# A change to a kernel

A Trainium2 kernel in Tile. Each change is traced through the code before it is run; then its result is given, and at the end why.

## The inputs

The reference program's inputs, by name, type and shape:

~~~text
x: float32 [4, 512, 512]
ctx_1024: float32 [4, 512, 256]
L0_xattn_Wq: float32 [128, 256]
L0_xattn_bq: float32 [128]
L0_xattn_Wk: float32 [128, 256]
L0_xattn_bk: float32 [128]
L0_ffn_ln1_w: float32 [512]
L0_ffn_ln2_w: float32 [512]
L0_ffn_wq: float32 [512, 2048]
L0_ffn_wk: float32 [512, 2048]
L0_ffn_wv: float32 [512, 2048]
L0_ffn_wo: float32 [2048, 512]
L0_ffn_gate_w: float32 [16, 512]
L0_ffn_eg_w: float32 [16, 352, 512]
L0_ffn_eu_w: float32 [16, 352, 512]
L0_ffn_ed_w: float32 [16, 512, 352]
L0_ffn_sg_w: float32 [704, 512]
L0_ffn_su_w: float32 [704, 512]
L0_ffn_sd_w: float32 [512, 704]
~~~

## The kernel

This version passes the check below. Parts that the changes do not touch are left out, as marked.

~~~python
import math
from contextlib import ExitStack
import concourse.bass as bass
import concourse.tile as tile
from concourse import mybir
from concourse.masks import make_identity
from concourse._compat import with_exitstack
F16 = mybir.dt.float16
F32 = mybir.dt.float32
I32 = mybir.dt.int32
U32 = mybir.dt.uint32
AF = mybir.ActivationFunctionType
ALU = mybir.AluOpType
AX = mybir.AxisListType
P = 128
B, S, D = 4, 512, 512
T = B * S
C = D // P
NT = S // P
CC = 256 // P
H, HD = 16, 128
G = 8
HG = H // G
GW = HG * HD
E, K, I = 16, 6, 352
SI = 704
G2 = 2 * I
IP = 3 * P
SR = SI - 5 * P
LB = T // P
CAP = 832
STEPS, DC = (3, 10), 32
CAPS = [CAP - DC * sum(r >= s for s in STEPS) for r in range(E)]
OFFS = [1 + sum(CAPS[:r]) for r in range(E + 1)]
FB = min(CAPS) // P
CUT = FB // 2 * P
CW = CAP - CUT
HB = 64
ON = 60
ROWS = E * T + 1
WS = 256.0
HS = 16.0
VS = 64.0
PS = 4096.0
GS = 8.0
LAG = 1
MLAG = 2
PSC = 1.0 / (HS * WS)
@with_exitstack
def xattn_moe_block_kernel(ctx: ExitStack, tc: tile.TileContext, x, xT, ctxT, wqkx, bqk, ln1, ln2,
                           wqk, wv, wo, gate, ew0, ew1, ed, sgu, sd, out, stop=None):
    nc = tc.nc
    const = ctx.enter_context(tc.tile_pool(name="const", bufs=1))
    hpool = ctx.enter_context(tc.tile_pool(name="hpool", bufs=4))
    dram = ctx.enter_context(tc.tile_pool(name="dram", bufs=1, space=bass.MemoryType.DRAM))
    psum = ctx.enter_context(tc.tile_pool(name="psum", bufs=1, space=bass.MemoryType.PSUM))
    NB = dict(a=3, s=3, w=2)
    def bank(tag, name):
        return psum.tile([P, 512], F32, tag=tag, name=name, bufs=NB[tag])
    pin = tc.keep_in_program_order
    def split(hi, lo, src, scale):
        return (nc.scalar.activation(hi, src, AF.Copy, scale=scale),
                nc.vector.scalar_tensor_tensor(lo, src, scale, hi, ALU.mult, ALU.subtract))
    def split1(hi, lo, src, eng=nc.vector):
        return (nc.scalar.activation(hi, src, AF.Copy),
                eng.tensor_tensor(lo, src, hi, ALU.subtract))
    def mm3(o, terms, start=True, stop=True, hold=None):
        n = len(terms)
        for j, (lh, ll, rh, rl) in enumerate(terms):
            ins = nc.tensor.matmul(o, lh, rh, start=start and j == 0, stop=False)
            if hold and j == 0:
                after(ins, hold)
            nc.tensor.matmul(o, lh, rl, start=False, stop=False)
            ins = nc.tensor.matmul(o, ll, rh, start=False, stop=stop and j == n - 1)
        return ins
    def flip(o, i):
        return nc.sync.dma_start_transpose(out=o, in_=i)
    def after(ins, first):
        tc.add_manual_dep(ins.ins, first.ins.name,
                          mybir.DependencyInfo(mybir.DependencyClass.NoSync, mybir.DependencyReason.DATA),
                          reason="order on the queue")
    mhalf = const.tile([P, NT], F32, name="mhalf")
    nc.vector.memset(mhalf, -0.5)
    def rsqrt(o, v, eps):
        n = o.shape[1]
        nc.vector.tensor_scalar(o, v, eps, None, ALU.add)
        return nc.gpsimd.tensor_tensor(o, o, mhalf[:, :n], ALU.pow)
    ident = const.tile([P, P], F32, name="ident")
    make_identity(nc, ident)
    tri = const.tile([P, P], F32, name="tri")
# ... lines 91 to 93 left out
    causal = const.tile([P, S], F32, name="causal")
    nc.vector.memset(causal, 0.0)
    nc.vector.tensor_scalar(causal[:, S - P:], tri, -1e9, None, ALU.mult)
    su = const.tile([P, P], F16, name="su")
    nc.vector.tensor_copy(su, tri)
    onesm = const.tile([P, P], F16, name="onesm")
    nc.vector.memset(onesm, 1.0)
    ioi = const.tile([P, E], I32, name="ioi")
    nc.gpsimd.iota(ioi, pattern=[[1, E]], base=0, channel_multiplier=0)
    ioe = const.tile([P, E], F32, name="ioe")
    nc.vector.tensor_copy(ioe, ioi)
    kp1 = const.tile([P, K], F32, name="kp1")
    nc.vector.tensor_scalar(kp1, ioe[:, :K], 1.0, None, ALU.add)
    ebase = const.tile([P, E], F32, name="ebase")
    nc.vector.tensor_scalar(ebase, ioe, float(T), 1.0, ALU.mult, ALU.add)
    iopi = const.tile([P, 1], I32, name="iopi")
    nc.gpsimd.iota(iopi, pattern=[[0, 1]], base=0, channel_multiplier=1)
    iop = const.tile([P, 1], F32, name="iop")
    nc.vector.tensor_copy(iop, iopi)
    hid_d = [dram.tile([P, NT, D], F32, name=f"hid_d{b}") for b in range(B)]
    x1_d = [dram.tile([P, NT, D], F32, name=f"x1_d{b}") for b in range(B)]
    wqk_d = [dram.tile([P, 2048], F16, name=f"wqk_d{h}") for h in range(H)]
    wv_d = [dram.tile([P, 8 * GW], F16, name=f"wv_d{g}") for g in range(G)]
    wo_d = [dram.tile([P, 2 * HG * D], F16, name=f"wo_d{g}") for g in range(G)]
    xs_d = dram.tile([ROWS, 2 * D], F16, name="xs_d")
    r_d = [dram.tile([P, NT, D], F32, name=f"r_d{b}") for b in range(B)]
    y_d = dram.tile([OFFS[E], D], F32, name="y_d")
    yo_d = dram.tile([ROWS, D], F32, name="yo_d")
    cw = const.tile([P, B * NT, K], F32, name="cw")
    tid = const.tile([P, B * NT, K], F32, name="tid")
    slot = const.tile([P, B * NT, K], F32, name="slot")
    slotu = const.tile([P, B * NT, K], U32, name="slotu")
    macc = const.tile([P, E], F16, tag="macc", name="macc0", bufs=3)
    nc.vector.memset(macc, 0.0)
    scat = []
    zz = {}
# ... lines 130 to 132 left out
    rp = rctx.enter_context(tc.tile_pool(name="rp", bufs=1, reuse_waits="tile"))
    h2ps = {}
    bctx = ctx.enter_context(ExitStack())
    def bpool(name, bufs=2, stack=None):
        return (stack or bctx).enter_context(tc.tile_pool(name=name, bufs=bufs, reuse_waits="tile"))
    actx = ctx.enter_context(ExitStack())
    ap_ = actx.enter_context(tc.tile_pool(name="ap", bufs=1, side="right", reuse_waits="tile"))
    at_ = actx.enter_context(tc.tile_pool(name="at", bufs=2, side="right", reuse_waits="tile"))
    asm = actx.enter_context(tc.tile_pool(name="asm", bufs=4, side="right", reuse_waits="tile"))
# ... lines 142 to 149 left out
    def feed(b):
        return nc.gpsimd if b > 1 else nc.sync
    def ctx_load(b):
        t = stg.tile([P, 1024], F32, tag="st", name="ct32").rearrange("p (c s) -> p c s", c=CC)
        feed(b).dma_start(t, ctxT[b])
        return t
    zero = causal[:, :S // 2].bitcast(F16)
    def warm(n, first=None):
        ps = bank("w", "warm")
        for _ in range(n):
            ins = nc.tensor.matmul(ps, onesm, zero, start=True, stop=True)
            if first:
                after(ins, first)
    warm(10)
    ct0 = ctx_load(0)
    wx32 = at_.tile([P, 2 * CC * P], F32, tag="f", name="wx32")
    nc.sync.dma_start(wx32, wqkx.rearrange("p a c d -> p (a c d)"))
    wxp = ap_.tile([P, 2, 2 * CC * P], F16, name="wxp")
    split(wxp[:, 0], wxp[:, 1], wx32, WS)
    bx = ap_.tile([P, 2], F32, name="bx")
    nc.sync.dma_start(bx, bqk)
    ln1b = ap_.tile([P, D], F32, name="ln1b")
    early_st, x2s = {}, {}
    def xattn(b):
        ct32 = ctx_load(b) if b else ct0
        def turned(j):
            t = (stg if b else wg).tile([P, 1024], F32, tag="st" if b else "wo", name="xT32")
            feed(b).dma_start(t, xT[b, j])
            return t
        if b == 0:
            xT32 = [turned(j) for j in range(2)]
        xt = (ap_ if b else x2p).tile([P, NT, D], F32, tag="xt" if b else "x2", name=f"xt{b}")
        feed(b).dma_start(xt, x[b].rearrange("(t p) d -> p t d", p=P))
        if b == 0:
            nc.sync.dma_start(ln1b, ln1.partition_broadcast(P))
            for nm, src in (("wqk0", wqk[0]), ("wv0", wv[0])):
                t = vp.tile([P, NT, 2, GW], F16, tag="vt", name=f"{nm}_st")
                early_st[nm] = t.rearrange("p t a d -> p (t a d)").bitcast(F32)
                nc.sync.dma_start(early_st[nm], src)
        ctp = ap_.tile([P, 2, CC, S], F16, tag="lnp", name="ctp")
        for j, ins in enumerate(split(ctp[:, 0], ctp[:, 1], ct32, HS)):
            if b == 1:
                after(ins, zz["calm"][j])
        spare = dict(pm=[(he, "pe3"), (xp, "h2"), (he, "pe3"), (xp, "x1t")],
                     pn=[(hq, "qk0"), (hq, "qk1"), (he, "pn3"), (rp, "h2p")], hh=[(he, "pn3"), (rp, "h2p")])
        spare.update(hu=spare["pm"], qf=spare["pm"])
        used = {}
        def tmp(nm, dt):
            n = 1024 if dt is F16 else S
            if b:
                return at_.tile([P, n], dt, tag="h" if dt is F16 else "f", name=nm)
            i = used[nm] = used.get(nm, -1) + 1
            pool, tag = spare[nm][i % len(spare[nm])]
            return pool.tile([P, n], dt, tag=tag, name=nm, bufs={"h2": 1, "x1t": 1, "h2p": 4}.get(tag))
        def pair(t):
            return t, t[:, :S], t[:, S:]
        def wide(nm):
            return (ap_ if b else ht).tile([P, 2 * C, S], F16, tag=nm if b else "pt", name=f"{nm}{b}")
        lnp = None if b else wide("lnp")
        ptp = wide("ptp")
        rs = asm.tile([P, NT], F32, name="rs4", bufs=2)
        nb = asm.tile([P, NT], F32, name="nb4", bufs=2)
        def stats():
            mv = asm.tile([P, NT, 2], F32, name="mvs", bufs=2)
            for m in range(NT):
                st = asm.tile([P, 6], F32, name="st")
                ins = nc.vector.bn_stats(st, xt[:, m, :])
                if b < 2:
                    after(ins, zz["hh", 0] if b else zz["sm", 0][1])
                nc.vector.bn_aggr(mv[:, m, :], st)
            ins = nc.vector.tensor_scalar(rs, mv[:, :, 1], 1e-5, PS * PS, ALU.add, ALU.mult)
# ... lines 221 to 226 left out
        def center(t):
            nc.gpsimd.tensor_scalar(xt[:, t, :], xt[:, t, :], nb[:, t:t + 1], None, ALU.add)
        def turn(j, t):
            hi, lo = (lnp[:, o + 2 * j:o + 2 * j + 2, :].rearrange("p c s -> p (c s)") for o in (0, C))
            ins = nc.scalar.activation(hi, t, AF.Copy)
            if b == 0:
                after(ins, zz["qf"])
            nc.gpsimd.tensor_tensor(lo, t, hi, ALU.subtract)
        qk = []
        for a in range(2):
            ps = bank("a", f"xq{b}_{a}")
            w0 = [a * CC * P + c * P for c in range(CC)]
            zz["xq"] = mm3(ps, [(wxp[:, 0, w0[c]:w0[c] + P], wxp[:, 1, w0[c]:w0[c] + P],
                      ctp[:, 0, c, :], ctp[:, 1, c, :]) for c in range(CC)],
                hold=zz["xm", 0, 3] if b == 1 and a >= 1 else None)
            t = ap_.tile([P, 2, S], F16, name=f"xqk{a}")
            qf = tmp("qf", F32)
            nc.scalar.activation(t[:, 0], ps, AF.Identity, bias=bx[:, a:a + 1], scale=PSC)
            zz["qf"] = nc.scalar.activation(qf, ps, AF.Identity, bias=bx[:, a:a + 1], scale=PSC)
            nc.vector.tensor_tensor(t[:, 1], qf, t[:, 0], ALU.subtract)
            qk.append(t)
        if b == 0:
            warm(8, zz["xq"])
# ... lines 250 to 254 left out
        for m in range(NT):
# ... lines 256 to 265 left out
            ps = bank("s", f"en{b}_{m}")
            last = mm3(ps, [(qk[0][:, 0, ml], qk[0][:, 1, ml], qk[1][:, 0], qk[1][:, 1])])
            nm = asm.tile([P, 1], F32, name="nm")
            ins = nc.vector.tensor_reduce(nm, ps, AX.X, ALU.max, negate=True)
            if b == 1:
                after(ins, zz["hh", 0])
            pm = tmp("pm", F32)
            sm = asm.tile([P, 1], F32, name="sm")
            nc.scalar.activation(pm, ps, AF.Exp, bias=nm, accum_out=sm)
            rc = asm.tile([P, 1], F32, name="rc")
            nc.vector.reciprocal(rc, sm)
            nc.vector.tensor_scalar(rc, rc, PS, None, ALU.mult)
            pn, hi, lo = pair(tmp("pn", F16))
            zz["sm", b] = split(hi, lo, pm, rc)
            zz["ptp", b] = flip(ptp[:, :, ml], pn)
            yield
        if b == 0:
            stats()
            after(nc.vector.tensor_scalar(ln1b, ln1b, HS, None, ALU.mult), zz["calm"][1])
            for t in range(NT):
                center(t)
            warm(22, last)
        if b < 2:
            x2s[b] = x2p.tile([P, NT, D], F32, tag="x2", name="x2")
        hT[b] = hpool.tile([P, 2 * C, S], F16, tag="hT", name=f"hT{b}")
        for t in range(NT):
            ps = bank("w", f"xm{b}_{t}")
            tl = slice(t * P, (t + 1) * P)
            xv = xt[:, t, :]
            zz["xm", b, t] = mm3(ps, [(lnp[:, c, tl], lnp[:, C + c, tl], ptp[:, c], ptp[:, C + c]) for c in range(C)])
            nc.vector.scalar_tensor_tensor(xv, ps, rs[:, t:t + 1], xv, ALU.mult, ALU.add)
            q = nc.gpsimd if b else nc.sync
            q.dma_start(x1_d[b][:, t, :], xv)
            st = asm.tile([P, 6], F32, name="st")
            nc.vector.bn_stats(st, xv)
            mv = asm.tile([P, 2], F32, name="mv")
            nc.vector.bn_aggr(mv, st)
            r2 = asm.tile([P, 2], F32, name="r2")
            nc.vector.tensor_scalar(r2[:, 0:1], mv[:, 1:2], 1e-5, None, ALU.add)
            nc.vector.tensor_scalar(r2[:, 1:2], mv[:, 1:2], 1.0 + 1e-6, 1e-11, ALU.mult, ALU.add)
            nc.gpsimd.tensor_tensor(r2, r2, mhalf[:, :2], ALU.pow)
            hu = tmp("hu", F32)
            nc.vector.scalar_tensor_tensor(hu, xv, mv[:, 0:1], ln1b, ALU.subtract, ALU.mult)
            yield
            nb = asm.tile([P, 1], F32, name="nb")
            nc.vector.scalar_tensor_tensor(nb, mv[:, 0:1], -1.0, r2[:, 0:1], ALU.mult, ALU.mult)
            hd = x2s[b][:, t] if b < 2 else tmp("hd", F32)
            nc.gpsimd.tensor_scalar(hd, xv, r2[:, 0:1], nb, ALU.mult, ALU.add)
            if b >= 2:
                q.dma_start(hid_d[b][:, t, :], hd)
            if stop == "A":
                nc.sync.dma_start(out[b, tl], hd)
            yield
            hh, hi, lo = pair(tmp("hh", F16))
            zz["hh", b] = split(hi, lo, hu, r2[:, 1:2])[1]
            zz["hT", b] = flip(hT[b][:, :, tl], hh)
            yield
    if stop == "A":
        for b in range(B):
            for _ in xattn(b):
                pass
        return
    bg = [xattn(b) for b in range(B)]
    def step(b, n=1):
        for _ in range(n):
            next(bg[b], None)
    step(0, 99)
    ln2b = const.tile([P, D], F32, name="ln2b")
    nc.sync.dma_start(ln2b, ln2.partition_broadcast(P))
    after(nc.vector.tensor_scalar(ln2b, ln2b, HS, None, ALU.mult), zz["calm"][1])
    zrow = xp.tile([1, D], F32, tag="x1t", name="zrow", bufs=1)
    nc.vector.memset(zrow, 0.0)
    nc.gpsimd.dma_start(y_d[0:1, :], zrow)
    nc.gpsimd.dma_start(yo_d[0:1, :], zrow)
    g32 = const.tile([P, C * E], F32, name="g32")
    nc.sync.dma_start(g32, gate)
    gtp = const.tile([P, 2, C, E], F16, name="gtp")
    gtf = gtp.rearrange("p a c e -> p a (c e)")
    for j, ins in enumerate(split(gtf[:, 0], gtf[:, 1], g32, WS)):
        after(ins, zz["calm"][j])
    step(1, 1 + 2 * NT)
    shx = {}
    def shared_pool():
        actx.close()
        sp = ctx.enter_context(tc.tile_pool(name="sp", bufs=1, side="right", reuse_waits="tile"))
        shx["p"] = ctx.enter_context(tc.tile_pool(name="ac0", bufs=1, side="right", reuse_waits="tile"))
        shw = shx["w"] = sp.tile([P, 2, C * 2 * SI], F16, name="shw")
        sdw = shx["d"] = sp.tile([P, 2, 6 * D], F16, name="sdw")
        for j in range(0, C * 2 * SI, 1024):
            pieces.append((shw[:, :, j:min(j + 1024, C * 2 * SI)], sgu[:, j:min(j + 1024, C * 2 * SI)]))
        for j in range(0, 6 * D, 1024):
            pieces.append((sdw[:, :, j:j + 1024], sd[:, j:j + 1024]))
    held, partner, seen, soon = {}, {}, set(), {}
    def wqk_of(b, h, behind=None):
        return fetch(b, h // HG, wp, "wqk", 1024, wqk[h], wqk_d[h], f"wqk{h}", behind)
    def wv_of(b, g, behind=None):
        return fetch(b, g, wg, "wv", C * GW, wv[g], wv_d[g], f"wv{g}", behind)
    def wo_of(b, g, behind=None):
        return fetch(b, g, wg, "wo", HG * D, wo[g], wo_d[g], f"wo{g}", behind)
    def fetch(b, g, pool, tag, n, src, scr, nm, behind=None):
        if behind and (nm not in seen or nm in soon):
            return
        if held.get(nm, (None,))[0] == (b, g):
            return None if behind else held.pop(nm)[1]
        w = soon.pop(nm, None)
        if w is None:
            w = pool.tile([P, 2, n], F16, tag=tag, name=f"{nm}_{b}")
            if nm in seen:
                ins = nc.scalar.dma_start(w.rearrange("p a n -> p (a n)"), scr)
                if behind:
                    after(ins, behind)
        if behind:
            soon[nm] = w
            return
        if (b, g) in partner:
            held[nm] = partner[b, g], w
        if nm in seen:
            return w
        seen.add(nm)
        first = nm in early_st
        if first:
            st_ = early_st[nm]
        else:
            st_ = stg.tile([P, 1024], F32, tag="st", name=f"{nm}_st")
            q = nc.sync if nm == "wqk1" else nc.gpsimd
            ins = q.dma_start(st_[:, :n], src)
            if nm == "wqk1":
                after(ins, zz["hT", 0])
        for j, ins in enumerate(split(w[:, 0], w[:, 1], st_[:, :n], WS)):
            if first:
                after(ins, zz["nb"] if j else zz["calm"][0])
        ins = (nc.sync if nm == "wqk0" else nc.gpsimd).dma_start(scr, w.rearrange("p a n -> p (a n)"))
        if nm != "wqk0":
            zz["pad"] = ins
        if nm == "wqk0":
            after(ins, zz["ptp", 0])
        return w
    pieces = []
    loaded = []
    def shared_weights():
        if loaded:
            dst, st_ = loaded.pop()
            for ins in split(dst[:, 0], dst[:, 1], st_, WS):
                pin(ins)
            if not pieces:
                nc.vector.tensor_copy(dst[SR:, 0, D:], dst[:SR, 1, D:])
        if pieces:
            dst, src = pieces.pop(0)
            n = src.shape[1]
            st_ = stg.tile([P, 1024], F32, tag="st", name="shst")[:, :n]
            pin(nc.gpsimd.dma_start(st_, src))
            loaded.append((dst, st_))
    mark = const.tile([1, 1], F16, name="mark")
    def pace(src):
        ins = nc.gpsimd.tensor_copy(mark, src)
        if "rrs" in zz:
            after(ins, zz["rrs"])
        for s in scats:
            after(ins, s)
        scats[:] = [ins]
    def scatter(n):
        while scat and n:
            tt, k = scat.pop(0)
            ins = nc.gpsimd.indirect_dma_start(
                out=xs_d, out_offset=bass.IndirectOffsetOnAxis(ap=slotu[:, tt, k:k + 1], axis=0),
                in_=h2ps[tt], in_offset=None)
            tc.declare_no_dep(ins.ins, group="scat", reason="the slots differ")
            tc.add_to_no_dep_group("scat", ins.ins)
            if scats:
                after(ins, scats[0])
            scats.append(ins)
            n -= 1
    scats = []
    def pad_rows(e):
        r = e * T + CAP + 1 - 3 * HB
        dst = xs_d[r:r + 3 * HB, :].rearrange("r d -> (r d)").rearrange("(p a n) -> p a n", p=P, a=2)
        src = causal[:, :S - P].bitcast(F16).unsqueeze(1).to_broadcast([P, 2, 2 * (S - P)])
        after(nc.gpsimd.dma_start(dst, src), zz["pad"])
    def route1(b, x2):
        ms = bsm.tile([P, NT], F32, name="rms")
        for t in range(NT):
            sq = (he.tile([P, D], F16, tag="pe1", name="rsq") if b == B - 1 else
                  xp.tile([P, D], F16, tag="h2", name="rsq", bufs=1))
            nc.scalar.activation(sq, x2[:, t, :], AF.Square, scale=1.0 / math.sqrt(D),
                                 accum_out=ms[:, t:t + 1])
        rr = bsm.tile([P, NT], F32, name="rrs")
        zz["rrs"] = rsqrt(rr, ms, 1e-6)
        h2T[b] = hpool.tile([P, 2 * C, S], F16, tag="hT", name=f"h2T{b}")
        for t in range(NT):
            tt = b * NT + t
            tl = slice(t * P, (t + 1) * P)
            h2 = (he.tile([P, D], F32, tag="pe3", name="h2") if b == B - 1 else
                  xp.tile([P, D], F32, tag="h2", name="h2", bufs=1))
            nc.vector.scalar_tensor_tensor(h2, x2[:, t, :], rr[:, t:t + 1], ln2b, ALU.mult, ALU.mult)
            h2p = h2ps[tt] = rp.tile([P, 2 * D], F16, tag="h2p", name="h2p", bufs=4)
            split1(h2p[:, :D], h2p[:, D:], h2, nc.vector if b == B - 1 else nc.gpsimd)
            zz["flip"] = flip(h2T[b][:, :, tl], h2p)
            if b < B - 1:
                rest.append((b, t, x2))
        if b == B - 1:
            pace(h2p[0:1, D:D + 1])
            for t, x1t in enumerate(x1s):
                after(nc.gpsimd.tensor_tensor(x1t, x1t, x2[:, t, :], ALU.add), scats[0])
                nc.gpsimd.dma_start(r_d[b][:, t, :], x1t)
    x1s = []
    def last_residual(b):
        for t, (pool, tag) in enumerate([(he, "pn3"), (he, "pn3"), (xp, "x1t"), (xp, "h2")]):
            x1t = pool.tile([P, D], F32, tag=tag, name="x1t", **({} if pool is he else dict(bufs=1)))
            nc.gpsimd.dma_start(x1t, x1_d[b][:, t, :])
            x1s.append(x1t)
    rest = []
    def rest_step():
        if rest:
            b, t, x2 = rest.pop(0)
            x1t = xp.tile([P, D], F32, tag="x1t", name="x1t", bufs=1)
            ins = nc.gpsimd.dma_start(x1t, x1_d[b][:, t, :])
            for s in scats[-1:]:
                after(ins, s)
            nc.gpsimd.tensor_tensor(x1t, x1t, x2[:, t, :], ALU.add)
            nc.gpsimd.dma_start(r_d[b][:, t, :], x1t)
    def route2(b):
        lg = bank("s", f"lg{b}")
        for t in range(NT):
            tl = slice(t * P, (t + 1) * P)
            n = 0
            for c in range(C):
                for a in range(2):
                    for e in range(2):
                        ins = nc.tensor.matmul(lg[:, t * E:(t + 1) * E], h2T[b][:, a * C + c, tl], gtp[:, e, c, :],
                                               start=n == 0, stop=n == 15)
                        if b == B - 1 and n == 0:
                            after(ins, zz["gu"])
                        n += 1
        bs = slice(b * NT, (b + 1) * NT)
        lgv = lg[:, :NT * E].rearrange("p (t e) -> p t e", e=E)
        mx = rp.tile([P, NT], F32, name="gmx", bufs=1)
        nc.vector.tensor_reduce(mx, lgv, AX.X, ALU.max)
        pr = rp.tile([P, NT, E], F32, name="gpr", bufs=1)
        nc.vector.tensor_tensor(pr, lgv, mx.unsqueeze(2).to_broadcast([P, NT, E]), ALU.subtract)
        zz["exp"] = nc.scalar.activation(pr, pr, AF.Exp, scale=PSC)
        sm = rp.tile([P, NT], F32, name="gsm", bufs=1)
        nc.vector.tensor_reduce(sm, pr, AX.X, ALU.add)
        rc = rp.tile([P, NT], F32, name="grc", bufs=1)
        nc.vector.reciprocal(rc, sm)
        nc.vector.tensor_tensor(pr, pr, rc.unsqueeze(2).to_broadcast([P, NT, E]), ALU.mult)
        v8 = rp.tile([P, NT, 8], F32, name="v8", bufs=1)
        i8 = rp.tile([P, NT, 8], U32, name="i8", bufs=1)
# ... lines 513 to 515 left out
        sv = rp.tile([P, NT], F32, name="gsv", bufs=1)
        nc.vector.tensor_reduce(sv, v8[:, :, :K], AX.X, ALU.add)
        rv = rp.tile([P, NT], F32, name="grv", bufs=1)
        nc.vector.reciprocal(rv, sv)
        ix = rp.tile([P, NT, K], F32, name="ix", bufs=1)
        nc.vector.tensor_copy(ix, i8[:, :, :K])
        oh = rp.tile([P, NT * K, E], F32, name="oh", bufs=1)
# ... lines 523 to 525 left out
        mf = rp.tile([P, NT, E], F32, name="mf", bufs=1)
        nc.vector.tensor_reduce(mf, oh.rearrange("p (t k) e -> p t e k", k=K), AX.X, ALU.add)
        mm = rp.tile([P, NT, E], F16, name="mm", bufs=1)
        nc.vector.tensor_copy(mm, mf)
        cs = mf
        for sft in (1, 2, 4, 8):
            nx = rp.tile([P, NT, E], F32, name="rcs", bufs=2)
# ... lines 533 to 537 left out
        zz[b] = oh, mm, cs, pr
    def route3(b):
# ... lines 540 to 543 left out
        for t in range(NT):
            o = rk[:, t * E:(t + 1) * E]
            ins = nc.tensor.matmul(o, su, mm[:, t, :], start=True, stop=False)
            if b == B - 1:
                after(ins, zz["gu"])
            nc.tensor.matmul(o, onesm, macc, start=False, stop=True)
            m2 = const.tile([P, E], F16, tag="macc", name=f"macc{b}_{t}", bufs=3)
            nc.gpsimd.tensor_tensor(m2, macc, mm[:, t, :], ALU.add)
            macc = m2
        rb = rp.tile([P, NT, E], F32, name="rb", bufs=1)
# ... lines 554 to 556 left out
        w4 = rp.tile([P, NT * K, E], F32, name="w4", bufs=1)
# ... lines 558 to 568 left out
        for t in range(NT):
            for k in range(K):
                scat.append((b * NT + t, k))
    vts, aos, qks, pts = {}, {}, {}, {}
    def values(b, g):
        hb = hT[b]
        wvt = wv_of(b, g).rearrange("p a (c d) -> p a c d", c=C)
        vt = vts[b, g] = vp.tile([P, NT, 2, GW], F16, tag="vt", name="vt")
        for t2 in range(0, NT, 2):
# ... lines 578 to 580 left out
            for t in range(t2, t2 + 2):
                tl = slice(t * P, (t + 1) * P)
                mm3(ps[:, t - t2], [(hb[:, c, tl], hb[:, C + c, tl], wvt[:, 0, c], wvt[:, 1, c])
                                    for c in range(C)])
            split(vt[:, t2:t2 + 2, 0], vt[:, t2:t2 + 2, 1], ps, VS * PSC)
    def queries(b, h):
        hb = hT[b]
        wt = wqk_of(b, h).rearrange("p l (a c d) -> p l a c d", a=2, c=C)
        qk = qks[b, h] = []
        pss = [bank("a", f"qk{b}_{h}_{a}") for a in range(2)]
        w = S // 2 if b == h == 0 else S
        for j in range(0, S, w):
# ... lines 593 to 597 left out
        for a, ps in enumerate(pss):
            t = hq.tile([P, 2, S], F16, tag=f"qk{a}", name=f"qkt{a}")
            zz["qk"] = split(t[:, 0], t[:, 1], ps, PSC * (4.0 / math.sqrt(HD) if a == 0 else 0.25))[0]
            qk.append(t)
    def scores(b, h):
        qk = qks[b, h]
        pt = pts[b, h] = ht.tile([P, 2 * NT, S], F16, tag="pt", name="pt")
        for t in range(NT):
# ... lines 606 to 611 left out
            if t == 0:
                low, ps = ps[:, P:], ps[:, :P]
            nc.tensor.matmul(ps[:, :w], qk[0][:, 0, tl], qk[1][:, 0, :w], start=True, stop=False)
            nc.tensor.matmul(ps[:, :w], qk[0][:, 0, tl], qk[1][:, 1, :w], start=False, stop=False)
            nc.tensor.matmul(ps[:, :w], qk[0][:, 1, tl], qk[1][:, 0, :w], start=False, stop=True)
            nm = bsm.tile([P, 1], F32, name="bnm")
            pe = he.tile([P, w], F32, tag=f"pe{t}", name=f"pe{t}")
            nc.vector.tensor_tensor_reduce(pe, ps[:, :w], causal[:, S - w:], -1.0, 3e38, ALU.add, ALU.min, nm)
            sm = bsm.tile([P, 1], F32, name="bsum")
            nc.scalar.activation(pe, pe, AF.Exp, bias=nm, scale=-1.0, accum_out=sm)
            rc = bsm.tile([P, 1], F32, name="brc")
            nc.vector.reciprocal(rc, sm)
            nc.vector.tensor_scalar(rc, rc, PS, None, ALU.mult)
            pn = he.tile([P, 2 * w], F16, tag=f"pn{t}", name=f"pn{t}")
            pv = pn.rearrange("p (k a q) -> p k a q", a=2, q=P)
            split(pv[:, :, 0], pv[:, :, 1], pe.rearrange("p (k q) -> p k q", q=P), rc)
            flip(pt[:, :2 * (t + 1), tl], pn)
    def attend(b, h):
        g, hh = divmod(h, HG)
        vt, pt = vts[b, g], pts[b, h]
        if hh == 0:
            aos[b, g] = vp.tile([P, HG, 2, S], F16, name="ao")
        ao = aos[b, g]
        pv = bank("w", f"av{b}_{h}")
        hl = slice(hh * HD, (hh + 1) * HD)
        for k in range(NT):
            mm3(pv[:, k * P:], [(vt[:, k, 0, hl], vt[:, k, 1, hl], pt[:, 2 * k, k * P:],
                                 pt[:, 2 * k + 1, k * P:])], start=k == 0, stop=k == NT - 1)
        zz["ao"] = split(ao[:, hh, 0], ao[:, hh, 1], pv, 1.0 / PS)[0]
    def project(b, g):
        if b not in x2s:
            x2s[b] = x2p.tile([P, NT, D], F32, tag="x2", name="x2")
            nc.gpsimd.dma_start(x2s[b], hid_d[b])
        ao, x2 = aos[b, g], x2s[b]
        wot = wo_of(b, g).rearrange("p a (c d) -> p a c d", c=HG)
        for t in range(NT):
            tl = slice(t * P, (t + 1) * P)
            ps = bank("w", f"wo{b}_{g}_{t}")
            mm3(ps, [(ao[:, j, 0, tl], ao[:, j, 1, tl], wot[:, 0, j], wot[:, 1, j]) for j in range(HG)])
            nc.vector.scalar_tensor_tensor(x2[:, t, :], ps, 1.0 / (VS * WS), x2[:, t, :], ALU.mult, ALU.add)
    accs = {}
    def residual(b):
        if b not in accs:
            pool = hpool if b else shx["p"]
            accs[b] = pool.tile([P, NT, D], F32, tag="hT", name=f"acc{b}")
            nc.sync.dma_start(accs[b], r_d[b])
        return accs[b]
    def gate_up(b, hid, tmp):
        shw = shx["w"]
        hs = []
        for ic in range(6):
            R = P if ic < 5 else SR
            h = hid(ic)
            hs.append(h)
            def proj(ps, a):
                o0 = ic * 8 * P + a * C * P
                zz["gu"] = mm3(ps, [(shw[:, 0, o0 + c * P:o0 + (c + 1) * P], shw[:, 1, o0 + c * P:o0 + (c + 1) * P],
                          h2T[b][:, c], h2T[b][:, C + c]) for c in range(C)])
# ... lines 670 to 684 left out
    def store(tt, acc):
        nc.sync.dma_start(out[tt // NT, (tt % NT) * P:(tt % NT + 1) * P, :], acc)
    def shared_down(b, hs, last=False, tick=lambda src: None):
        sdw = shx["d"]
# ... lines 689 to 701 left out
    def early_hid(ic):
        if ic % 3 == 0:
            t = ht.tile([P, 2 * NT, S], F16, tag="pt", name="hs0")
            halves.append(t.rearrange("p (i a) s -> p i a s", a=2))
        return halves[-1][:, ic % 3]
    early = gate_up(0, early_hid,
                    lambda: stg.tile([P, 1024], F32, tag="st", name="sg0")[:, :S])
    NH = B * H
    path = [(0, 0), (0, 1)]
    for b in range(0, B, 2):
        path += [(b + i, g) for g in range(2, G) for i in range(2)]
        path += [(b + i, g) for g in range(2) for i in range(1, 3) if b + i < B]
    partner.update((p, q) for p, q in zip(path, path[1:]) if p[1] == q[1])
    heads = [(b, g * HG + j) for b, g in path for j in range(HG)]
    ends = [max(i for i, (b, _) in enumerate(heads) if b == j) + LAG + 1 for j in range(B)]
    opened = set()
    left = {b: G for b in range(B)}
    agenda = {}
    ready = []
    bring = iter([j for j in range(2, B) for _ in range(5 * NT + 1)])
    for n in range(NH + LAG + 1):
        if n < NH:
            b, h = heads[n]
            if b not in opened:
                opened.add(b)
                step(b, 99)
                if b == B - 1:
                    shared_pool()
            parts = [queries(b, h)]
            if h % HG == 0:
                parts.append(values(b, h // HG))
            if n == 0:
                parts.reverse()
                for p in parts:
                    next(p)
            for p in parts:
                for _ in p:
                    pass
            if n + HG < NH:
                b, h = heads[n + HG]
                wqk_of(b, h, zz["qk"])
                if h % HG == 0:
                    wv_of(b, h // HG, zz["qk"])
        m = n - LAG
        if n == NH:
            last_residual(B - 1)
        if n >= NH:
            for ic in range(3 * (n - NH), 3 * (n - NH) + 3):
                hs0 = next(early)
                if scat:
                    pace(hs0[ic][0:1, 0, 0:1])
                    scatter(-(-len(scat) // (6 - ic)))
        if ready:
            b, g = ready.pop()
            project(b, g)
            left[b] -= 1
            if not left[b]:
                route1(b, x2s[b])
                agenda[n + 2] = agenda[n + 3] = b
                if stop == "B":
                    nc.sync.dma_start(out[b].rearrange("(t p) d -> p t d", p=P), x2s[b])
        if n < NH:
            scores(*heads[n])
        if 0 <= m < NH:
            b, h = heads[m]
            attend(b, h)
            if h % HG == HG - 1:
                ready.append((b, h // HG))
                wo_of(b, h // HG, zz["ao"])
        if n in agenda and n < NH:
            b = agenda[n]
            if n + 1 in agenda:
                route2(b)
            else:
                route3(b)
        if m > 0 and (rest or scat):
            pace(aos[heads[m - 1][0], heads[m - 1][1] // HG][0:1, heads[m - 1][1] % HG, 1, 0:1])
        rest_step()
        if scat and n < NH:
            scatter(-(-len(scat) // (min(x for x in ends if x > n) - n + (4 if n > NH - 3 else 0))))
        shared_weights()
        if H // 2 <= n < H // 2 + E:
# ... lines 784 to 793 left out
    st2 = ctx.enter_context(tc.tile_pool(name="st2", bufs=2, side="right", reuse_waits="tile"))
    def up(b):
        return gate_up(b, lambda ic: st2.tile([P, 2, S], F16, name="hs", bufs=6), lambda: st2.tile([P, S], F32, name="sgt"))
    def drip(n, src):
        if scat:
            pace(src)
            scatter(n)
# ... lines 801 to 808 left out
    cnt = const.tile([P, E], F32, name="cnt")
    nc.vector.tensor_copy(cnt, cps[:, :E])
    key = rp.tile([P, E], F32, tag="gmx", name="key", bufs=1)
    nc.vector.scalar_tensor_tensor(key, cnt, float(E), ioe, ALU.mult, ALU.subtract)
    sq = rp.tile([P, E, E], F32, tag="w4", name="sq", bufs=1)
    nc.vector.tensor_tensor(sq, key.unsqueeze(1).to_broadcast([P, E, E]),
                            key.unsqueeze(2).to_broadcast([P, E, E]), ALU.is_gt)
    rank = const.tile([P, E], F32, name="rank")
# ... lines 817 to 820 left out
    whof = rp.tile([P, E], F32, tag="gsm", name="whof", bufs=1)
    nc.vector.tensor_reduce(whof, sq, AX.X, ALU.add)
    who = const.tile([1, E], I32, name="who")
    nc.vector.tensor_copy(who, whof[0:1, :])
    def shrink(o, r, n, t):
        nc.vector.tensor_scalar(o, r, float(STEPS[0]), float(-DC), ALU.is_ge, ALU.mult)
        for s_ in STEPS[1:]:
            nc.vector.tensor_scalar(t, r, float(s_), float(-DC), ALU.is_ge, ALU.mult)
            nc.vector.tensor_tensor(o, o, t, ALU.add)
        return o
# ... lines 831 to 833 left out
    residual(2)
    after(zz["exp"], zz["silu", 1, 1])
    rctx.close()
    xin = ctx.enter_context(tc.tile_pool(name="xin", bufs=3, reuse_waits="tile"))
    mw = ctx.enter_context(tc.tile_pool(name="mw", bufs=2, reuse_waits="tile"))
    mp = ctx.enter_context(tc.tile_pool(name="mp", bufs=2, reuse_waits="tile"))
    ms1 = ctx.enter_context(tc.tile_pool(name="ms1", bufs=1, reuse_waits="tile"))
    GA = G2 - HB
    NA = C * GA
    def part(dsts, src, n, order=None):
        st_ = mw.tile([P, IP * 4], F32, tag="est", name="est", bufs=3)
        src(st_[:, :n])
        o = 0
        for hi, lo in dsts:
            w = math.prod(hi.shape[1:])
            v = st_[:, o:o + w]
            if len(hi.shape) == 3:
                v = v.rearrange("p (a b) -> p a b", a=hi.shape[1])
            for j, ins in enumerate(split(hi, lo, v, WS)):
                if order == 0:
                    pin(ins)
                elif order == 1:
                    after(ins, zz["acc", 2] if j else zz["hs", 2][0])
            o += w
    def weights(load, order=None):
        wt = mw.tile([P, 2, NA], F16, name="wt")
        wb = mw.tile([P, C, 2, HB], F16, name="wb")
        dt = mw.tile([P, 2, 3 * D], F16, name="dt")
        for j in range(2):
            cl, ca = slice(j * 2, j * 2 + 2), slice(j * 2 * GA, (j + 1) * 2 * GA)
            part([(wt[:, 0, ca], wt[:, 1, ca]), (wb[:, cl, 0], wb[:, cl, 1])],
                 lambda o, j=j: load(o, (ew0, ew1)[j]), 2 * G2, order)
        part([(dt[:, 0], dt[:, 1])], lambda o: load(o, ed), 3 * D, order)
        return wt, wb, dt
    here = {}
    def seat(r):
        here[r] = nc.values_load(who[0:1, r:r + 1], engines=[mybir.EngineType.SP], min_val=0, max_val=E - 1)
    def ranked_weights(r):
        def load(dst, src):
            nc.sync.dma_start(dst, src[bass.ds(here[r] * P, P), :])
        return weights(load, r)
    NL = LB - FB
    thr = ms1.tile([P, NL], F32, name="thr")
    after(nc.vector.tensor_scalar(thr, ioe[:, FB:], float(P), None, ALU.mult), zz["hs", 1][1])
    cape, ct = (ms1.tile([P, E], F32, name=nm) for nm in ("cape", "capt"))
    nc.vector.tensor_scalar(cape, shrink(cape, rank, E, ct), float(CAP), None, ALU.add)
    gt = ms1.tile([P, E, NL], F32, name="gt")
# ... lines 881 to 883 left out
    mt = ms1.tile([P, E], F32, name="mt")
    nc.vector.tensor_reduce(mt, gt, AX.X, ALU.add)
    cs = mt
    for sft in (1, 2, 4, 8):
        nx = ms1.tile([P, E], F32, name=f"cs{sft}")
# ... lines 889 to 891 left out
    tot = ms1.tile([1, 1], I32, name="tot")
    nc.vector.tensor_copy(tot, cs[0:1, E - 1:E])
    fl = ms1.tile([P, E], F32, name="fl")
    nc.vector.tensor_scalar(fl, cs, iop, None, ALU.is_le)
    ex = ms1.tile([P, 1], F32, name="ex")
    nc.vector.tensor_reduce(ex, fl, AX.X, ALU.add)
    nc.vector.tensor_tensor(fl, fl, mt, ALU.mult)
    eb = ms1.tile([P, 1], F32, name="eb")
    nc.vector.tensor_reduce(eb, fl, AX.X, ALU.add)
    ri = ms1.tile([P, 1], F32, name="ri")
# ... lines 902 to 905 left out
    def spread(v, base, nm):
        dg = ms1.tile([P, P], F16, tag="dg", name=nm + "d")
        nc.vector.tensor_scalar(dg, ident, v, None, ALU.mult)
        wps = bank("s", nm + "p")
        nc.tensor.matmul(wps[:, :P], onesm, dg, start=True, stop=True)
        wf = ms1.tile([P, P], F32, tag="wf", name=nm + "f")
        nc.vector.tensor_scalar(wf, wps[:, :P], float(P), iop, ALU.mult, ALU.add)
        w = ms1.tile([P, P], U32, name=nm)
        nc.vector.tensor_scalar(w, wf, base, None, ALU.add)
        return w
# ... lines 916 to 918 left out
    def rows_in(e, h):
        lo, n = h * CUT, CAPS[e] - CUT if h else CUT
        t = xts[e, h] = xin.tile([P, 2 * C, n], F16, tag="xT", name="xT")
        flip(t, xs_d[bass.ds(here[e] * T + (1 + lo), n), :])
    seat(0)
    nxt = ranked_weights(0)
# ... lines 925 to 930 left out
    N = B * NT * K
    sf, tf = (v.rearrange("p t k -> p (t k)") for v in (slot, tid))
    rk, lt, rt, yr = (ms1.tile([P, N], F32, name=nm) for nm in ("rkk", "rlt", "rrt", "ryr"))
    yru = ms1.tile([P, B * NT, K], U32, name="yru")
    yrc = ms1.tile([P, B * NT, K], U32, name="yrc")
    nc.vector.scalar_tensor_tensor(rk, tf, -float(T), sf, ALU.mult, ALU.add)
    n = NT * K
    for b in range(B):
        oh = mp.tile([P, CW], F32, tag="sg", name="roh")[:, :n * E].rearrange("p (n e) -> p n e", e=E)
        ts = slice(b * n, (b + 1) * n)
        after(nc.vector.tensor_tensor(oh, tf[:, ts].unsqueeze(2).to_broadcast([P, n, E]),
                                      ioe.unsqueeze(1).to_broadcast([P, n, E]), ALU.is_equal), zz["hs", 1][1])
        nc.vector.tensor_tensor(oh, oh, rank.unsqueeze(1).to_broadcast([P, n, E]), ALU.mult)
# ... lines 944 to 948 left out
    cc = mp.tile([P, CW], F32, tag="sg", name="rcc")[:, :N]
    ct2 = mp.tile([P, CW], F32, tag="hf", name="rct")[:, :N]
# ... lines 951 to 955 left out
    ng, m8 = (ms1.tile([P, B * NT, 8], F32, name=nm) for nm in ("yng", "ym8"))
    after(nc.vector.memset(ng, -1e6), zz["hs", 1][1])
    yv = yr.rearrange("p (t k) -> p t k", k=K)
    nc.vector.tensor_scalar(ng[:, :, :K], yv, -1.0, None, ALU.mult)
# ... lines 960 to 963 left out
    cws = ms1.tile([P, B * NT, K], F32, name="cws")
    for b in range(B):
        eq = mp.tile([P, CW], F32, tag="sg", name="req")[:, :n * K].rearrange("p (t j k) -> p t j k", j=K, k=K)
# ... lines 967 to 971 left out
    RI = (P, P, I - 2 * P)
    pend = []
    count = [0]
    def gate_up_rows(wt, wb, xT, w, half, tick=lambda: None):
# ... lines 976 to 978 left out
        hT = mp.tile([P, 3, 2 * CW], F16, name="hT_e")
        m = w - half
        def cut(ic, R, hf):
            nc.scalar.activation(hT[:R, ic, :w], hf, AF.Copy)
            nc.vector.tensor_tensor(hT[:R, ic, w + half:2 * w], hf[:, :m], hT[:R, ic, :m], ALU.subtract)
            if half:
                nc.vector.tensor_tensor(hT[:R, ic, w:w + half], hf[:, m:], hT[:R, ic, m:w], ALU.subtract)
        for ic in range(2):
# ... lines 987 to 991 left out
            sg = mp.tile([P, CW], F32, name="sg")[:, :w]
            nc.scalar.activation(sg, pg, AF.Silu, scale=PSC)
            hf = mp.tile([P, CW], F32, name="hf")[:, :w]
# ... lines 995 to 1005 left out
        M, Q = P // 2, P // 4
        hf = mp.tile([P, CW], F32, name="hf")[:, :w]
        sa = mp.tile([P, CW], F32, name="sg")[:, :w]
        nc.scalar.activation(sa[M:], pa[:M], AF.Silu, scale=PSC)
        nc.vector.scalar_tensor_tensor(hf[:M], pa[M:], GS * PSC, sa[M:], ALU.mult, ALU.mult)
        sb = mp.tile([P, D], F32, tag="sb", name="sb")[:, :w]
# ... lines 1012 to 1018 left out
    def down_rows(dt, hT, lo, n, ll, put):
        ps = bank("s", f"y{lo}")
        yt = mp.tile([P, D], F32, name="yt")
        if n == P:
            mm3(ps, [(hT[:R, ic, lo:lo + P], hT[:R, ic, ll:ll + P],
                      dt[:R, 0, ic * D:(ic + 1) * D], dt[:R, 1, ic * D:(ic + 1) * D]) for ic, R in enumerate(RI)])
            nc.scalar.activation(yt, ps, AF.Copy, scale=1.0 / (GS * WS))
        else:
            for ic, R in enumerate(RI):
                for a in range(2):
                    nc.tensor.matmul(ps[:2 * n], hT[:R, ic, lo:lo + 2 * n], dt[:R, a, ic * D:(ic + 1) * D],
                                     start=ic == a == 0, stop=ic == 2 and a == 1)
            y2 = mp.tile([P, D], F32, tag="sb", name="y2")
            nc.scalar.activation(y2[:n], ps[n:2 * n], AF.Copy, scale=1.0 / (GS * WS))
            nc.vector.scalar_tensor_tensor(yt[:n], ps[:n], 1.0 / (GS * WS), y2[:n], ALU.mult, ALU.add)
        put(yt[:n])
    def flush(tick=lambda: None):
        while pend:
            down_rows(*pend.pop(0))
            tick()
    def expert(wd, e):
        wt, wb, dt = wd
        def put(r):
            return lambda yt: nc.sync.dma_start(y_d[r:r + yt.shape[0], :], yt)
        for h in range(2):
            w = CAPS[e] - CUT if h else CUT
            half = w % P
            hT = gate_up_rows(wt, wb, xts.pop((e, h)), w, half, tick)
            flush(tick)
            for lo in range(0, w, P):
                pend.append((dt, hT, lo, min(P, w - lo), w + half + lo, put(OFFS[e] + h * CUT + lo)))
            yield
    def extra(o):
        def load(dst, src):
            nc.gpsimd.indirect_dma_start(out=dst, out_offset=None, in_=src,
                                         in_offset=bass.IndirectOffsetOnAxis(ap=wix[:, o:o + 1], axis=0))
        wt, wb, dt = weights(load)
        xg = mp.tile([P, 2 * D], F16, name="xg", bufs=1)
        nc.gpsimd.indirect_dma_start(out=xg, out_offset=None, in_=xs_d,
                                     in_offset=bass.IndirectOffsetOnAxis(ap=xix[:, o:o + 1], axis=0))
        xT = xin.tile([P, 2 * C, P], F16, tag="xT", name="xTo")
        flip(xT, xg)
        hT = gate_up_rows(wt, wb, xT, P, 0)
        def put(yt):
            nc.gpsimd.indirect_dma_start(out=yo_d, out_offset=bass.IndirectOffsetOnAxis(ap=xix[:, o:o + 1], axis=0),
                                         in_=yt, in_offset=None)
# ... lines 1065 to 1069 left out
    def place():
        i = ring["n"] % ring["w"]
        if i == 0:
            ring["t"] = ring["new"]()
        ring["n"] += 1
        return ring["t"][:, i]
    def lookahead(new, w, keep):
        ring.update(n=0, w=w, new=new, keep=keep)
    def gather():
        k, idx, wgt, src, tt = todo.pop(0)
        yg = place()
        nc.gpsimd.indirect_dma_start(out=yg, out_offset=None, in_=src,
                                     in_offset=bass.IndirectOffsetOnAxis(ap=idx[:, tt, k:k + 1], axis=0))
        gathered.append((k, tt, wgt, yg))
        add(ring["keep"])
    def add(keep):
        while len(gathered) > keep:
            k, tt, wgt, yg = gathered.pop(0)
            acc = residual(tt // NT)[:, tt % NT]
            pin(nc.vector.scalar_tensor_tensor(acc, yg, wgt[:, tt, k:k + 1], acc, ALU.mult, ALU.add))
            if k == K - 1 and tt not in late:
                store(tt, acc)
    def gather_all(keep=None):
        while todo:
            gather()
        if keep is not None:
            add(keep)
    def want(k, idx, wgt, src):
        todo.extend((k, idx, wgt, src, tt) for tt in range(B * NT))
    def tick():
        left = ring["steps"]
        ring["steps"] = max(left - 1, 1)
        for _ in range(-(-len(todo) // left)):
            gather()
    lookahead(lambda: st2.tile([P, 1, D], F32, tag="hs", name="yg", bufs=6), 1, 5)
    ring["steps"] = 1
    for e in range(E):
        wd = nxt
        for h, _ in enumerate(expert(wd, e)):
            if h == 0 and e > E - K:
                gather_all()
                want(e - (E - K) - 1, yrc, cws, y_d[:OFFS[e], :])
# ... lines 1112 to 1119 left out
    lookahead(lambda: xin.tile([P, 3, D], F32, tag="xT", name="yg"), 3, 7)
# ... lines 1121 to 1136 left out
def _pc(a, n):
    return a.reshape(n, 128, -1).transpose(1, 0, 2)
def host_layout(i):
# ... lines 1140 to 1151 left out
    r["wv"] = g("wv").reshape(C, P, G, GW).transpose(2, 1, 0, 3)
    r["wo"] = g("wo").reshape(G, HG, P, D).transpose(0, 2, 1, 3)
    for n in ("wqk", "wv", "wo"):
        r[n] = r[n].reshape(r[n].shape[0], P, -1)
# ... lines 1156 to 1160 left out
    r["ew0"], r["ew1"] = np.concatenate([egu[..., :G2 - 64].reshape(2, E * P, -1),
                                         egu[..., G2 - 64:].reshape(2, E * P, -1)], 2)
    ed = np.pad(g("ed_w").transpose(0, 2, 1), ((0, 0), (0, IP - I), (0, 0)))
    r["ed"] = ed.reshape(E, 3, P, D).transpose(0, 2, 1, 3).reshape(E * P, 3 * D)
    sg, su = (_pc(g(n).T, C) for n in ("sg_w", "su_w"))
# ... lines 1166 to 1170 left out
_OUTS = [((B, S, D), "float32")]
def kernel(**inputs):
# ... lines 1173 to 1179 left out
    for name, a in host_layout(inputs).items():
        arrays[f"in_{name}_dram"] = a
        args.append(nc.dram_tensor(f"in_{name}_dram", a.shape, _mybir.dt.from_np(a.dtype), kind="ExternalInput").ap())
    for i, (shape, dtype) in enumerate(_OUTS):
        dt = _mybir.dt.from_np(_np.dtype(dtype))
        args.append(nc.dram_tensor(f"out_{i}_dram", shape, dt, kind="ExternalOutput").ap())
# ... lines 1186 to 1190 left out
~~~

## The check

Each version is built for the chip and then run in the instruction-level simulator with its race detector on. The run must end, and the outputs must be finite and agree with the reference within bounds. A version can fail by a data race, a semaphore race, a deadlock, NaN or inf, wrong values, a read of memory that it has not written, or a refusal by the build. The simulator fills memory that was never written with NaN and refuses most reads of bytes that still belong to an earlier tile. Tile gives a tile its slot at its first write; tiles of one tag take their slots in the order in which the code first writes them, while other ready work may be reordered; a deadlock over slots is found when the kernel is built. The race detector takes semaphore waits and drains, with what follows from them, as order. Queue order serves between TensorE's matmuls and transposes, except in the row-tile case below; on another engine it does not order a compute instruction's write after an earlier compute instruction's read, whatever the distance. It also counts as data races, when nothing orders them, two engines on one PSUM bank and 32-partition quadrant, reads included; two matmuls from different row tiles of one tiling mode into one bank and quadrant; and two Pool instructions in which different Q7 cores both read or both write the same 16 partitions, the cores being counted from each operand's start partition. A wait on an engine's compute instruction covers its earlier compute instructions. Most reads of SBUF or PSUM bytes last written under another tensor's name are refused, padding included.

## Change 1, to the kernel above

~~~diff
--- before.py
+++ after.py
@@ -294,8 +294,8 @@
             xv = xt[:, t, :]
             zz["xm", b, t] = mm3(ps, [(lnp[:, c, tl], lnp[:, C + c, tl], ptp[:, c], ptp[:, C + c]) for c in range(C)])
             nc.vector.scalar_tensor_tensor(xv, ps, rs[:, t:t + 1], xv, ALU.mult, ALU.add)
-            q = nc.gpsimd if b else nc.sync
-            q.dma_start(x1_d[b][:, t, :], xv)
+            if b == 0:
+                nc.sync.dma_start(x1_d[b][:, t, :], xv)
             st = asm.tile([P, 6], F32, name="st")
             nc.vector.bn_stats(st, xv)
             mv = asm.tile([P, 2], F32, name="mv")
@@ -312,12 +312,14 @@
             hd = x2s[b][:, t] if b < 2 else tmp("hd", F32)
             nc.gpsimd.tensor_scalar(hd, xv, r2[:, 0:1], nb, ALU.mult, ALU.add)
             if b >= 2:
-                q.dma_start(hid_d[b][:, t, :], hd)
+                nc.gpsimd.dma_start(hid_d[b][:, t, :], hd)
             if stop == "A":
                 nc.sync.dma_start(out[b, tl], hd)
             yield
             hh, hi, lo = pair(tmp("hh", F16))
-            zz["hh", b] = split(hi, lo, hu, r2[:, 1:2])[1]
+            first, zz["hh", b] = split(hi, lo, hu, r2[:, 1:2])
+            if b:
+                after(nc.scalar.dma_start(x1_d[b][:, t, :], xv), first)
             zz["hT", b] = flip(hT[b][:, :, tl], hh)
             yield
     if stop == "A":
@@ -388,18 +390,22 @@
         else:
             st_ = stg.tile([P, 1024], F32, tag="st", name=f"{nm}_st")
             q = nc.sync if nm == "wqk1" else nc.gpsimd
-            ins = q.dma_start(st_[:, :n], src)
+            zz["pad"] = ins = q.dma_start(st_[:, :n], src)
             if nm == "wqk1":
                 after(ins, zz["hT", 0])
         for j, ins in enumerate(split(w[:, 0], w[:, 1], st_[:, :n], WS)):
             if first:
                 after(ins, zz["nb"] if j else zz["calm"][0])
-        ins = (nc.sync if nm == "wqk0" else nc.gpsimd).dma_start(scr, w.rearrange("p a n -> p (a n)"))
-        if nm != "wqk0":
-            zz["pad"] = ins
         if nm == "wqk0":
-            after(ins, zz["ptp", 0])
+            after(nc.sync.dma_start(scr, w.rearrange("p a n -> p (a n)")), zz["ptp", 0])
+        else:
+            unsaved.append((scr, w))
         return w
+    unsaved = []
+    def save(behind, keep):
+        if len(unsaved) > keep:
+            scr, w = unsaved.pop(0)
+            after(nc.scalar.dma_start(scr, w.rearrange("p a n -> p (a n)")), behind)
     pieces = []
     loaded = []
     def shared_weights():
@@ -737,11 +743,15 @@
             for p in parts:
                 for _ in p:
                     pass
+            save(zz["qk"], len(parts))
             if n + HG < NH:
                 b, h = heads[n + HG]
                 wqk_of(b, h, zz["qk"])
                 if h % HG == 0:
                     wv_of(b, h // HG, zz["qk"])
+            b, h = heads[n]
+            if h % HG == HG - 1:
+                wo_of(b, h // HG, zz["qk"])
         m = n - LAG
         if n == NH:
             last_residual(B - 1)
@@ -765,9 +775,9 @@
         if 0 <= m < NH:
             b, h = heads[m]
             attend(b, h)
+            save(zz["ao"], 1)
             if h % HG == HG - 1:
                 ready.append((b, h // HG))
-                wo_of(b, h // HG, zz["ao"])
         if n in agenda and n < NH:
             b = agenda[n]
             if n + 1 in agenda:
~~~

### Trace

1. Hunks in diff order.
   - xattn: the store of `xv` to `x1_d[b]` stays on sync for b = 0. For b ≥ 1 it leaves gpsimd and follows the `hh` split, on scalar.
   - xattn: the `hid_d` store names `nc.gpsimd` directly, for b ≥ 2.
   - fetch: `zz["pad"]` now names the load DMA. The store of each split weight to `scr` (`wqk_d`, `wv_d`, `wo_d`) becomes an entry in `unsaved`, except for `wqk0`.
   - New `save(behind, keep)`: pops the oldest entry and stores it from scalar.
   - Main loop: `save(zz["qk"], len(parts))` is added, and the `wo_of(..., behind)` prefetch moves from after attend to the odd head's own iteration. Tag "wo" of `wg` is concerned.
   - Main loop: `save(zz["ao"], 1)` follows attend.

2. The `x1_d` store. `xv` is a view of `xt`, written last by the `scalar_tensor_tensor` before the first yield of the trip. Between that write and the new store, `xv` is only read (bn_stats, `hu`, `hd`). Tile holds `xt` until its last accessor and gives the DMA its wait on the vector write. The readers of `x1_d[b]`, in `rest_step` and `last_residual`, come after `step(b, 99)` has drained the generator. `after(dma, first)` joins two scalar instructions in forward order. SBUF to DRAM, F32 to F32, is legal on that queue. The `hid_d` line is the same operation, since `q` was gpsimd for b ≥ 2.

3. `zz["pad"]`. `wqk1` sets it to a sync DMA, but `wqk2` at n = 2 overwrites it with a gpsimd one, as does every later fresh fetch. The loop prints `H // 2 <= n < H // 2 + E`, so its guarded lines begin at n = 8; they are left out. If `pad_rows` is called there, the edge targets a gpsimd load already in the program. No cycle is visible.

4. Moved wo prefetch. Group q has heads 2q and 2q+1; attend of head 2q+1 is at n = 2q+2, and project is at n = 2q+3. The new prefetch is at n = 2q+1, ahead of the project of group q-1 in the same trip. Could a partner get a second tile, or the wrong one?
   - (1,2), q = 3, n = 7: `wo2` is not in `seen` yet, so it returns. project(0,2) then fetches it fresh and sets `held` for (1,2).
   - (2,0), q = 15, n = 31: `wo0` sits in `soon` from n = 29, so it returns. project(1,0) pops it and holds it for (2,0).
   - (1,1), q = 16, n = 33: `wo1` is requested while `wo0` is still held until project(2,0) at n = 33. project(2,0) does not depend on the new tile, so the slot wait is one-way.
   - Last: (3,1), q = 31, n = 63, projected at n = 65, which `range(NH + LAG + 1)` reaches.
   The tile handed to each project is the right one.

5. Slots and the delayed saves. The contents of `unsaved` by hand:
   - n = 0: `wv0` appended, keep 2, none popped.
   - n = 1: [wv0, wqk1], keep 1, `wv0` is stored.
   - n = 2: [wqk1, wqk2, wv1], keep 2 stores `wqk1`; after attend `wqk2` is stored.
   - n = 3: [wv1, wqk3] stores `wv1`; project adds `wo0`; attend's save stores `wqk3`.
   - n = 4: [wo0, wqk4, wv2] stores `wo0`, then `wqk4`.
   - n = 5: stores `wv2`, project adds `wo1`, stores `wqk5`. n = 6 adds nothing. n = 7 adds `wo2` and stores `wo1`.
   - n = 8: [wo2, wqk6, wv3] stores `wo2`, then `wqk6`. n = 9 stores `wv3` and keeps `wqk7`. n = 11 adds `wo3` and stores `wqk7`.
   This repeats every four trips up to n = 27.

6. Can a delayed save block a slot it needs itself? The tightest place is n = 27. The prefetch of `wqk1` for n = 29 wants a "wqk" slot while `wqk15` is unsaved. The bufs of `wp` are left out. With two, the slot waits for the store of `wqk15`, which comes later in the same trip, behind `zz["ao"]` of head 26. That attend needs `pts`, `vts` and PSUM, not the new `wqk1` tile, so other ready work goes ahead and no cycle shows.

7. Does every scratch tensor get its store before it is read back? The group (0,7) starts at n = 24, with these trips:
   - n = 24: [wo6, wqk14, wv7] stores `wo6`, then `wqk14`.
   - n = 25: [wv7, wqk15] stores `wv7`; [wqk15] stays.
   - n = 26: [wqk15], keeps 2 and 1, nothing stored.
   - n = 27: keep 1, nothing; project(0,7) fetches `wo7` fresh, giving [wqk15, wo7]; `save(zz["ao"], 1)` stores `wqk15`. [wo7] remains.
   There are 16 wqk, 8 wv and 8 wo names, less `wqk0`: 31 entries. After `wo7` every name is in `seen`, so nothing is appended again.

8. Does a later call release `wo7`? `save` pops only under `len(unsaved) > keep`. The keeps are `len(parts)`, which is 1 or 2 (running the generators does not shorten the list), and the constant 1. With one entry, 1 > 1 is false on every trip from 28 to 65. `save` is a new name and the diff shows only these two calls, so no left-out line calls it. The last entry is never stored, and `wo_d[7]` has no writer at all.

9. Is `wo_d[7]` read? The path of b = 2 contains (2,7), then (3,7). Group (2,7) is q = 28: (1,0), (2,0), (1,1), (2,1) are 14 to 17, and (2,g) is 18 + 2(g - 2). At n = 57 `wo_of(2, 7, zz["qk"])` finds `wo7` in `seen`, absent from `soon`, and not held, since the copy for (1,7) was popped at n = 29. It makes a new tile and issues `nc.scalar.dma_start(w..., scr)` from `wo_d[7]`. The bytes are DRAM that the kernel never wrote, so NaN in the simulator. project(2,7) at n = 59 would feed them into `x2`.

10. Weighing. The unwritten read of step 9 is certain on every schedule, because no store for `wo_d[7]` exists. The slot waits of steps 4 and 6 look one-way, and the `x1_d` move holds. If the DMA read were not itself refused, NaN would reach the output, which makes E the second reading. The forecast is a refusal of the read of memory never written.

Verdict before the run: it reads memory that it has not written, or goes out of bounds (chance of passing: 3 in 100).

### Result

The version produced NaN or inf.

~~~text
NonfiniteError: wo_d7_134 has 262144 nan elements, 100%
~~~

## Trying a fix

Steps 7 to 9 found it: `wo_d7_134` is `wo_d[7]`, and its 262144 NaN elements, 100%, are P × 2·HG·D = 128 × 2048, so nothing stored it. The constant keep in `save(zz["ao"], 1)` strands the last entry; it must become 0 once all names are seen.

~~~diff
--- before.py
+++ after.py
@@ -776,5 +776,5 @@
             b, h = heads[m]
             attend(b, h)
-            save(zz["ao"], 1)
+            save(zz["ao"], 1 if len(seen) < 2 * H else 0)
             if h % HG == HG - 1:
                 ready.append((b, h // HG))
~~~

`seen` reaches 16 + 8 + 8 = 32 names at n = 27, where the call still stores `wqk15`; at n = 28 it stores `wo7`, before `project(1, 7)` at n = 29 and the reload at n = 57. Earlier trips are unchanged. The store only adds a reader of a tile already held until n = 29, so a slot cycle is unlikely. A race in the moved DMAs, hidden by the NaN stop, remains the main risk. Chance of passing: 88 in 100.

The patched version passed the check.

The run confirms that `wo_d[7]` is written before its reload and that no race or deadlock lay behind the NaN; the patched version was not run on a chip. The patch cures the fault: it empties the list and gives up no part of the change. "it must become 0" is too strong: a keep of 0 in the other call, `save(zz["qk"], len(parts))`, at n = 28 would store `wo7` too. A much later trip would be no safe choice: the tile of `wo7` keeps its slot until its store is done, later "wo" tiles want slots as well, and the bufs of `wg` are not printed.

## Why change 1 failed

The deciding rule comes from the code: a keep of at least 1 never empties the list, so the last entry leaves only if something is appended behind it, and nothing is appended once every name is in `seen`. The original kernel was protected because `fetch` issued the store to `scr` itself. A chip would be harmed as well (not run): the code gives group 7 of the last two batches whatever bytes DRAM held as output-projection weights.

The trace in hindsight. The cause was reached. The form was not quite: step 10 says "The forecast is a refusal of the read of memory never written", while the run was reported as NaN or inf, the class that step ranked second; the message names the scratch tensor itself, not the output. Steps 7 to 9 decided it, and their counts hold.

Step 6 rested on the unprinted bufs of `wp`, and step 3 on left-out lines. The patched version keeps the moved wo prefetch, the `x1_d` store and `zz["pad"]`, and it still stores `wqk15` at n = 27, after the prefetch of `wqk1`. It passed, so neither doubt hid a fault, though whether the slot wait of step 6 arises at all still depends on the unprinted bufs. The runs showed no second fault.

To carry over. When stores are deferred into a list drained by a keep threshold, run the list to its last append and check that a later call can still pop the final entry before its scratch tensor is read back.
